# A change to a kernel

A Trainium2 kernel in raw Bass. Each change is traced through the code before it is run; then its result is given, and at the end why.

## The inputs

The reference program's inputs, by name, type and shape:

~~~text
x: float32 [32, 112, 512]
ctx_512: float32 [32, 375, 128]
L0_xattn_Wq: float32 [512, 512]
L0_xattn_Wkv_expand: float32 [1024, 128]
L0_xattn_Wout: float32 [512, 512]
L0_ffn_gate_w: float32 [8, 512]
L0_ffn_expert_fc1: float32 [8, 352, 512]
L0_ffn_expert_fc2: float32 [8, 352, 512]
L0_ffn_expert_proj: float32 [8, 512, 352]
L0_ffn_shared_fc1: float32 [1408, 512]
L0_ffn_shared_fc2: float32 [1408, 512]
L0_ffn_shared_proj: float32 [512, 1408]
L0_ffn_shared_gate_w: float32 [1, 512]
~~~

## The kernel

This version passes the check below. Parts that the changes do not touch are left out, as marked.

~~~python
from contextlib import ExitStack
import numpy as np
import concourse.bass as bass
from concourse import mybir
F32 = mybir.dt.float32
F32R = mybir.dt.float32r
I32 = mybir.dt.int32
ALU = mybir.AluOpType
ACT = mybir.ActivationFunctionType
AX = mybir.AxisListType
P = 128
SEQ = 112
C = 512
KC = C // P
HEADS = 16
HD = C // HEADS
LAT = 128
EXPERTS = 8
TB = 4
PEELED = 3
GT = TB * SEQ
JOB = 512
JT = JOB // P
FE = 352
F_CHUNKS = [(0, 128), (128, 128), (256, 96)]
FS = 1408
SC = FS // P
# ... lines 28 to 30 left out
def at_least(eng, sem, count):
    if isinstance(count, int) and count <= 0:
        return
    eng.wait_ge(sem, count)
# ... lines 35 to 44 left out
class Turns:
# ... lines 46 to 55 left out
    def nth(self, g, j, stage, part=0):
        if stage not in ("xT", "q", "k") and j < 0:
            g, j = g - 1, j + TB
        b = self.bank(stage, part)
        if isinstance(g, int):
            return sum(len(self.of(i, b)) for i in range(g)) + self.of(g, b).index((j, stage, part)) + 1
        all_of = [key for key, _, bank in TURNS if bank == b]
        return sum(len(self.of(i, b)) for i in range(PEELED)) + (g - PEELED) * len(all_of) + all_of.index((j, stage, part)) + 1
    def bank(self, stage, part=0):
        return next(bank for key, _, bank in TURNS if key[1:] == (stage, part))
def build_program(nc, x, ctxT, wq, wkv, wout, gates, w_experts, w_shared, out):
    NB = x.shape[0]
    NG = NB // TB
    NTOK = NB * SEQ
    NJOBS = (2 * NTOK + EXPERTS * (JOB - 1)) // JOB
    LIST = -(-NTOK // JOB) * JOB
    CHUNKS = LIST // JOB
    SLOTS = (EXPERTS - 1) * LIST + (NJOBS - EXPERTS + 1) * JOB
    SLOTS = max(SLOTS, EXPERTS * LIST)
    assert NB % TB == 0 and NG >= 6 and SLOTS % P == 0
    WJ = 2 * KC * FE + 3 * C
    WS = (2 * KC + 4) * P
    ctx = ExitStack()
    with ctx:
# ... lines 80 to 83 left out
        x1_dram = nc.dram_tensor("x1_dram", [NTOK, C], F32).ap()
        normed_dram = nc.dram_tensor("normed_dram", [NTOK, C], F32).ap()
        normedT_dram = nc.dram_tensor("normedT_dram", [NG, P, KC * GT], F32).ap()
        lists_dram = nc.dram_tensor("lists_dram", [SLOTS, 1], I32).ap()
        expert_out_dram = nc.dram_tensor("expert_out_dram", [NJOBS * JOB, C], F32).ap()
        route_dram = nc.dram_tensor("route_dram", [NG, SEQ, 7 * TB], F32).ap()
        psum = ctx.enter_context(nc.psum_tensor("psum", [P, 8, 512], F32))
        def bank(b, rows=P, cols=512):
            return psum[0:rows, b, 0:cols]
        ident = keep("ident", [P, P])
        jobs_i = keep("jobs_i", [1, 2 * NJOBS], I32)
        prefer = keep("prefer", [SEQ, TB, EXPERTS])
        moved = keep("moved", [SEQ, TB, EXPERTS])
        wj_raw = keep("wj_raw", [P, WJ])
# ... lines 98 to 100 left out
        wq_hi, wq_lo = sa("wq_hi", [P, KC, C], F32R), sa("wq_lo", [P, KC, C], F32R)
        wkv_hi, wkv_lo = sa("wkv_hi", [P, 2 * C], F32R), sa("wkv_lo", [P, 2 * C], F32R)
        wout_hi, wout_lo = sa("wout_hi", [P, KC, C], F32R), sa("wout_lo", [P, KC, C], F32R)
# ... lines 104 to 113 left out
        x_in = sa("x_in", [SEQ, TB, C])
        x_res = sa("x_res", [SEQ, 2, C])
        xn1 = sa("xn1", [SEQ, TB, C])
# ... lines 117 to 119 left out
        xT_hi, xT_lo = sa("xT_hi", [P, KC, GT], F32R), sa("xT_lo", [P, KC, GT], F32R)
        ctx_in = sa("ctx_in", [LAT, GT])
        ctx_hi, ctx_lo = sa("ctx_hi", [LAT, GT], F32R), sa("ctx_lo", [LAT, GT], F32R)
        qT, kT = sa("qT", [P, KC, GT]), sa("kT", [P, KC, GT])
        v_sb = sa("v_sb", [SEQ, 2, C])
# ... lines 125 to 134 left out
        x1 = sa("x1", [SEQ, 2, C])
        xn2 = sa("xn2", [SEQ, 2, C])
        xn2T = sa("xn2T", [P, 2, KC, SEQ])
        logits = sa("logits", [SEQ, TB, EXPERTS + 1])
        rt = {n: sa("rt_" + n, [SEQ, TB, EXPERTS]) for n in
              ("z", "e", "p", "eq", "w", "one1", "one2", "rest", "rank", "pick")}
        rt1 = {n: sa("rt1_" + n, [SEQ, TB]) for n in ("m", "s", "r", "w", "g", "ge", "g2")}
        route = sa("route", [SEQ, 7, TB])
        slots_i = sa("slots_i", [SEQ, 2, TB], I32)
        chosen = sa("chosen", [SEQ, TB + 1, EXPERTS])
        jb = {n: sa("jb_" + n, [SEQ, EXPERTS]) for n in ("total", "n", "end", "begin", "rows")}
        job_no = sa("job_no", [1, NJOBS, EXPERTS])
        job_w = sa("job_w", [1, NJOBS, EXPERTS])
        job_f = sa("job_f", [1, 4, NJOBS])
        wkv_raw = sa("wkv_raw", [P, 2 * C])
        phase_a.close()
# ... lines 151 to 156 stand in the diff
        job_ids = [sc(f"job_ids{i}", [P, JT], I32) for i in range(2)]
        xg = [sc(f"xg{i}", [P, JT, C]) for i in range(2)]
        gT_hi, gT_lo = sc("gT_hi", [P, KC, JOB], F32R), sc("gT_lo", [P, KC, JOB], F32R)
# ... lines 160 to 182 stand in the diff
            "ctx_loaded ctx_hi_made ctx_split "
            "stats1 rstd1_made xn1_ready stats2 rstd2_made xn2_ready "
            "smax_made max_made scores_done exp_done xT_hi_made attnT_hi_made attnT_split rinv_made rinv_spread "
            "router_z router_exp choice_step choice_ready slot_step slots_ready lists_stored ids_moved stat1_raw stat2_raw z_step "
            "route_stored table_step table_ready pow_step "
            "waits_over phase_a_done").split()
        S = {n: sem(n) for n in names}
        w_loaded = [sem(f"w_loaded{n}") for n in range(3)]
        x_loaded = [sem(f"x_loaded{j}") for j in range(TB)]
        xres_loaded = [sem(f"xres_loaded{i}") for i in range(2)]
        x1_stored = [sem(f"x1_stored{i}") for i in range(2)]
        xn2_stored = [sem(f"xn2_stored{i}") for i in range(2)]
        xn2T_stored = [sem(f"xn2T_stored{i}") for i in range(2)]
# ... lines 196 to 200 left out
        CN = ("wc_hi_made wc_split hc_hi_made hc_split gT_hi_made "
              "proj_c_done y_filled y_emptied y_stored phase_c_done").split()
# ... lines 203 to 205 left out
        BN = ("ws_hi_made ws_split nT_loaded nT_hi_made nT_split hs_hi_made "
              "hs_split proj_s_done shared_filled shared_added base_loaded route_b_loaded slot_b_step slot_b_made "
              "routed_added out_stored").split()
        S.update({n: sem(n) for n in BN})
        ws_loaded = [sem(f"ws_loaded{i}") for i in range(2)]
        routed_loaded = [sem(f"routed_loaded{i}") for i in range(2)]
        filled_b = {b: sem(f"filled_b{b}") for b in range(4, 8)}
# ... lines 213 to 225 left out
        def jobs(eng, body):
            pairs = (NJOBS - 2 - 3) // 2
            for n in range(3):
                body(n, n % 2)
            with eng.Fori(0, pairs) as i:
                body(2 * i + 3, 1)
                body(2 * i + 4, 0)
            for n in range(3 + 2 * pairs, NJOBS):
                body(n, n % 2)
        def last_job(n):
            return isinstance(n, int) and n == NJOBS - 1
        def is_job(n):
            return not isinstance(n, int) or n < NJOBS
# ... lines 239 to 241 left out
        def nth_b(g, i):
            return g * (6 if i % 2 == 0 else 5) + i // 2 + 1
        def wait_h_c(eng, n, i):
            eng.wait_ge(emptied_c[JOB_TURNS["h2"][i]], nth_c(n, "h2", i))
        def wait_h_s(eng, g, i):
            eng.wait_ge(emptied_b[5 + 2 * (i % 2)], nth_b(g, i))
# ... lines 248 to 256 left out
        WEIGHTS = [(wkv, wkv_raw[:, :], wkv_hi[:, :], wkv_lo[:, :])]
        for n, (w, hi, lo) in enumerate(((wq, wq_hi, wq_lo), (wout, wout_hi, wout_lo))):
            WEIGHTS.append((w, wj_raw[:, n * KC * C:(n + 1) * KC * C],
                            hi[:, :, :].rearrange("p k n -> p (k n)"), lo[:, :, :].rearrange("p k n -> p (k n)")))
        def wait_filled(eng, g, j, stage, part=0):
            eng.wait_ge(filled[turns.bank(stage, part)], nth(g, j, stage, part))
        def wait_emptied(eng, g, j, stage, part=0):
            eng.wait_ge(emptied[turns.bank(stage, part)], nth(g, j, stage, part))
# ... lines 265 to 273 left out
        def settled(eng):
            eng.sem_inc(S["waits_over"], 1)
        def is_first(g):
            return isinstance(g, int) and g == 0
# ... lines 278 to 283 left out
        def _(sp):
# ... lines 285 to 296 left out
            sp.dma_start(wj_raw[:, :], w_experts[0]).then_inc(wjraw_loaded[0], 16)
            def body(g):
                if before(g, NG - 1):
                    sp.wait_ge(S["ctx_split"], g + 1)
                    sp.dma_start(ctx_in[:, :], ctxT[bass.ds(g + 1, 1)].rearrange("a p n -> (a p) n")).then_inc(S["ctx_loaded"], 16)
                for j in range(TB):
                    t = g * TB + j
                    if there(g, j, 2):
                        wait_emptied(sp, g, j, "proj")
                        sp.dma_start(x1_rows[bass.ds(t - 2, 1)].rearrange("a s c -> (a s) c"),
                                     x1[:, j % 2, :]).then_inc(x1_stored[j % 2], 16)
                    if there(g, j, 0):
                        sp.dma_start(x_res[:, j % 2, :],
                                     x[bass.ds(t, 1)].rearrange("a s c -> (a s) c")).then_inc(xres_loaded[j % 2], 16)
                    if there(g, j, 3):
                        sp.wait_ge(S["xn2_ready"], t - 2)
                        sp.dma_start(normed_rows[bass.ds(t - 3, 1)].rearrange("a s c -> (a s) c"),
# ... lines 314 to 316 left out
                        sp.dma_start(normedT_dram[bass.ds(g3, 1)].rearrange("a p (k b s) -> (a p) k b s", k=KC, b=TB)[:, :, j3, :],
                                     xn2T[:, (j + 1) % 2, :, :]).then_inc(xn2T_stored[(j + 1) % 2], 16)
                    if before(g, NG - 2):
                        sp.wait_ge(S["xn1_ready"], t + TB + 1)
                        sp.dma_start(x_in[:, j, :],
                                     x[bass.ds(t + 2 * TB, 1)].rearrange("a s c -> (a s) c")).then_inc(x_loaded[j], 16)
                if routes(g):
                    sp.wait_ge(S["slots_ready"], g - 1)
                    sp.dma_start(route_dram[bass.ds(g - 2, 1)].rearrange("a s c -> (a s) c"),
                                 route[:, :, :].rearrange("s f b -> s (f b)")).then_inc(S["route_stored"], 16)
            groups(sp, body, 2)
            for i in range(2):
                sp.wait_ge(x1_stored[i], 16 * NB // 2)
                sp.wait_ge(xn2_stored[i], 16 * NB // 2)
                sp.wait_ge(xn2T_stored[i], 16 * NB // 2)
            sp.wait_ge(S["route_stored"], 16 * NG)
            sp.wait_ge(wjraw_loaded[0], 16)
            sp.wait_ge(S["gates_loaded"], 16)
            sp.sem_inc(S["phase_a_done"], 1)
            lists_of = lists_dram.rearrange("(r p j) a -> r p (j a)", p=P, j=JT)
            rows_of = expert_out_dram.rearrange("(r p j) c -> r p (j c)", p=P, j=JT)
# ... lines 338 to 343 stand in the diff
                settled(sp)
                row = sp.value_load(jobs_i[0:1, bass.ds(n + NJOBS, 1)], min_val=0, max_val=SLOTS // JOB - 1)
                sp.dma_start(job_ids[p][:, :], lists_of[bass.ds(row, 1)].rearrange("a p j -> (a p) j")).then_inc(ids_loaded[p], 16)
            def load_weights(n, p):
                if not (isinstance(n, int) and n < 2):
                    sp.wait_ge(S["wc_split"], 2 * (n - 1))
                settled(sp)
                expert = sp.value_load(jobs_i[0:1, bass.ds(n, 1)], min_val=0, max_val=EXPERTS - 1)
                sp.dma_start(wj_raws[p][:, :], w_experts[bass.ds(expert, 1)].rearrange("a p n -> (a p) n")).then_inc(wjraw_loaded[p], 16)
            load_ids(0, 0)
            load_ids(1, 1)
            load_weights(1, 1)
            def job_body(n, p):
# ... lines 357 to 378 stand in the diff
                    sp.dma_start(out_rows[bass.ds(g - 1, 1)].rearrange("a s b c -> (a s) b c"), base[:, :, :]).then_inc(S["out_stored"], 16)
# ... lines 380 to 390 stand in the diff
            sp.wait_ge(S["shared_added"], TB * NG)
            sp.dma_start(out_rows[NG - 1], base[:, :, :]).then_inc(S["out_stored"], 16)
            sp.wait_ge(S["out_stored"], 16 * NG)
        @block.tensor
        def _(pe):
            def product(out_ap, pairs):
                n, last = 0, 3 * len(pairs) - 1
                for (ah, al), (bh, bl) in pairs:
                    for u, v in ((ah, bh), (ah, bl), (al, bh)):
                        mm = pe.matmul(out_ap, u, v, start=(n == 0), stop=(n == last))
                        n += 1
                return mm
            def take(g, j, stage, part=0):
                count = nth(g, j, stage, part) - 1
                b = turns.bank(stage, part)
                at_least(pe, emptied[b], count)
                return b
            def front(g):
                pe.wait_ge(S["xn1_ready"], (g + 1) * TB)
                for half in ((0, 1), (2, 3)):
# ... lines 411 to 415 left out
                    if is_first(g):
                        pe.wait_ge(S["w_split"], 1)
                    pe.wait_ge(S["ctx_split"], g + 1)
                    for m in half:
                        b, cols = take(g, -1, "k", m), slice(m * P, (m + 1) * P)
                        product(bank(b, P, GT), [((wkv_hi[:, cols], wkv_lo[:, cols]), (ctx_hi[:, :], ctx_lo[:, :]))]).then_inc(filled[b], 1)
                if is_first(g):
# ... lines 423 to 425 left out
                for m in range(KC):
                    b, cols = take(g, -1, "q", m), slice(m * P, (m + 1) * P)
                    product(bank(b, P, GT), [((wq_hi[:, k, cols], wq_lo[:, k, cols]), (xT_hi[:, k, :], xT_lo[:, k, :]))
                                             for k in range(KC)]).then_inc(filled[b], 1)
            def step(g, j):
                t = g * TB + j
                tok = slice(j * SEQ, (j + 1) * SEQ)
                if there(g, j, 0):
                    def masks(i):
                        if not (is_first(g) and j == 0):
# ... lines 436 to 438 left out
                    if is_first(g) and j == 0:
# ... lines 440 to 479 left out
                if there(g, j, 0):
                    b = take(g, j, "value")
                    product(bank(b, SEQ), [((ctx_hi[:, tok], ctx_lo[:, tok]), (wkv_hi[:, C:2 * C], wkv_lo[:, C:2 * C]))]).then_inc(filled[b], 1)
# ... lines 483 to 488 left out
                if there(g, j, 2):
                    if is_first(g):
# ... lines 491 to 495 left out
                if there(g, j, 3):
                    if is_first(g):
# ... lines 498 to 521 left out
            pe.sem_inc(S["phase_a_done"], 1)
            def take_c(n, stage, i):
                b = JOB_TURNS[stage][i]
                at_least(pe, emptied_c[b], nth_c(n, stage, i) - 1)
                return b
            def tokens(n, p, ks):
                for k in ks:
                    if k == 0:
                        pe.wait_ge(gathered[p], times(16 * JT, n, p))
                    b = take_c(n, "xT", k)
                    for j in range(JT):
                        mm = pe.transpose(psum[:, b, j * P:(j + 1) * P], xg[p][:, j, k * P:(k + 1) * P], ident[:, :])
                    mm.then_inc(filled_c[b], 1)
            def hidden(n, p, i):
                at, rows = F_CHUNKS[i]
                for c, stage in enumerate(("h1", "h2")):
                    b = take_c(n, stage, i)
                    pairs = []
                    for k in range(KC):
                        cols = slice(c * KC * FE + k * FE + at, c * KC * FE + k * FE + at + rows)
                        pairs.append(((wj_hi[p][:, cols], wj_lo[p][:, cols]), (gT_hi[:, k, :], gT_lo[:, k, :])))
                    product(bank(b, rows, JOB), pairs).then_inc(filled_c[b], 1)
            def project(n, p, i):
                rows = F_CHUNKS[i][1]
                pe.wait_ge(S["hc_split"], 3 * n + i + 1)
                if i == 0:
                    pe.wait_ge(S["wc_split"], 2 * (n + 1))
                    at_least(pe, S["y_emptied"], JT * n)
                cols = slice(2 * KC * FE + i * C, 2 * KC * FE + (i + 1) * C)
                w_hi, w_lo = wj_hi[p][0:rows, cols], wj_lo[p][0:rows, cols]
                for j in range(JT):
                    tok = slice(j * P, (j + 1) * P)
                    a_hi, a_lo = hc_hi[0:rows, i, tok], hc_lo[0:rows, i, tok]
                    for q, (u, v) in enumerate(((a_hi, w_hi), (a_hi, w_lo), (a_lo, w_hi))):
                        mm = pe.matmul(bank(j), u, v, start=(i == 0 and q == 0), stop=(i == 2 and q == 2))
                mm.then_inc(S["y_filled" if i == 2 else "proj_c_done"], 1)
            def job_body(n, p):
                for k in range(KC):
                    pe.wait_ge(emptied_c[JOB_TURNS["xT"][k]], nth_c(n, "xT", k))
                pe.wait_ge(S["wc_split"], 2 * n + 1)
                hidden(n, p, 0)
                hidden(n, p, 1)
                project(n, p, 0)
                hidden(n, p, 2)
                if not last_job(n):
                    tokens(n + 1, 1 - p, (0, 1))
                project(n, p, 1)
                if not last_job(n):
                    tokens(n + 1, 1 - p, (2, 3))
# ... lines 571 to 577 stand in the diff
                    pe.wait_ge(S["ws_split"], i + 1)
                if i == 0:
                    pe.wait_ge(S["nT_split"], KC * (g + 1))
                for c in range(2):
                    b = 4 + 2 * (i % 2) + c
                    at_least(pe, emptied_b[b], nth_b(g, i) - 1)
# ... lines 584 to 596 stand in the diff
                    for q, (u, v) in enumerate(((a_hi, w_hi), (a_hi, w_lo), (a_lo, w_hi))):
                        mm = pe.matmul(bank(j, SEQ), u, v, start=(i == 0 and q == 0), stop=(i == SC - 1 and q == 2))
                mm.then_inc(S["proj_s_done"], 1)
            def shared_body(g):
                hidden_s(g, 0)
                for i in range(1, SC):
                    hidden_s(g, i)
                    project_s(g, i - 1)
                project_s(g, SC - 1)
            shared_groups(pe, shared_body)
        @block.scalar
        def _(act):
            def weights_hi(n):
                act.wait_ge(w_loaded[n], 16)
                act.activation(WEIGHTS[n][2], WEIGHTS[n][1], ACT.Copy).then_inc(S["w_hi_made"], 1)
            for n in range(3):
                weights_hi(n)
            def body(g):
                if there(g, -1, 0):
                    def evacuate(stage, dst, m):
                        b = turns.bank(stage, m)
                        wait_filled(act, g, -1, stage, m)
                        act.activation(dst[:, m, :], bank(b, P, GT), ACT.Copy).then_inc(emptied[b], 1)
                    if not is_first(g):
                        wait_filled(act, g - 1, -1, "q", 3)
                        act.wait_ge(S["scores_done"], 2 * g * TB)
                    for half in ((0, 1), (2, 3)):
                        for k in half:
                            wait_filled(act, g, -1, "xT", k)
                            act.activation(xT_hi[:, k, :], bank(turns.bank("xT", k), P, GT), ACT.Copy).then_inc(S["xT_hi_made"], 1)
# ... lines 627 to 630 left out
                for j in range(TB):
# ... lines 632 to 636 left out
                    if there(g, j, 1):
# ... lines 638 to 640 left out
                        act.activation(rinv_wide[:, :, :], rinv[:, :].unsqueeze(2).to_broadcast([SEQ, HEADS, HD]), ACT.Copy).then_inc(S["rinv_spread"], 1)
# ... lines 642 to 645 left out
                        act.activation(rinvT[:, :], bank(b, P, GT), ACT.Copy).then_inc(emptied[b], 1)
                        for i in range(4):
                            b = turns.bank("probsT", i)
                            wait_filled(act, g, j, "probsT", i)
                            act.activation(probsT[:, 4 * i:4 * i + 4, :].rearrange("s h q -> s (h q)"), bank(b, SEQ, GT), ACT.Copy).then_inc(emptied[b], 1)
                    if there(g, j, 0):
                        at_least(act, S["rinv_made"], t - 1)
# ... lines 653 to 660 left out
                    if there(g, j, 1):
# ... lines 662 to 664 left out
                        act.activation(aT_hi[:, (j + 1) % 2, :, :].rearrange("p k s -> p (k s)"), attnT[:, :], ACT.Copy).then_inc(S["attnT_hi_made"], 1)
            groups(act, body, 0)
            act.wait_ge(S["exp_done"], 2 * NB)
            act.sem_inc(S["phase_a_done"], 1)
            def tokens_hi(n, ks):
                for k in ks:
                    if k == 0 and not (isinstance(n, int) and n == 0):
                        act.wait_ge(filled_c[5], nth_c(n - 1, "h2", 2))
                    b = JOB_TURNS["xT"][k]
                    act.wait_ge(filled_c[b], nth_c(n, "xT", k))
                    act.activation(gT_hi[:, k, :], bank(b), ACT.Copy).then_inc(S["gT_hi_made"], 1)
            def silu_c_of(n, i):
                rows = F_CHUNKS[i][1]
                b = JOB_TURNS["h1"][i]
                if not (isinstance(n, int) and n == 0):
                    wait_h_c(act, n - 1, i)
                act.wait_ge(filled_c[b], nth_c(n, "h1", i))
                act.activation(silu_c[0:rows, i, :], bank(b, rows), ACT.Silu).then_inc(emptied_c[b], 1)
            def h_hi_of(n, i):
                rows = F_CHUNKS[i][1]
                if not (isinstance(n, int) and n == 0):
# ... lines 686 to 691 stand in the diff
                silu_c_of(n, 1)
                h_hi_of(n, 1)
                silu_c_of(n, 2)
                if not last_job(n):
                    tokens_hi(n + 1, (0, 1))
# ... lines 697 to 702 stand in the diff
                for j in range(2):
                    act.activation(y_c[:, j, :], bank(j), ACT.Copy).then_inc(S["y_emptied"], 1)
            act.wait_ge(S["phase_a_done"], 5)
            act.wait_ge(wjraw_loaded[0], 16)
            for part in W_PARTS:
                act.activation(wj_hi[0][:, part], wj_raw[:, part], ACT.Copy).then_inc(S["wc_hi_made"], 1)
            tokens_hi(0, range(KC))
# ... lines 710 to 725 stand in the diff
                    act.activation(silu_s[:, :], bank(b, P, GT), ACT.Silu).then_inc(emptied_b[b], 1)
# ... lines 727 to 742 stand in the diff
            pool.memset(ident[:, :], 0.0).then_inc(S["pow_step"], 1)
            pool.memset(mask_f[:, :], 0.0).then_inc(S["pow_step"], 1)
            pool.memset(before_f[:, :], 1.0).then_inc(S["pow_step"], 1)
            pool.memset(neg_half[:, :], -0.5).then_inc(S["consts_made"], 1)
            pool.memset(ones_f[:, :], 1.0).then_inc(S["consts_made"], 1)
            pool.memset(zero_ids[:, :], 0).then_inc(S["consts_made"], 1)
            pool.iota(token_id[:, :], pattern=[[SEQ, TB]], base=0, channel_multiplier=1).then_inc(S["consts_made"], 1)
            pool.wait_ge(S["pow_step"], 3)
            pool.affine_select(out=ident[:, :], in_=ident[:, :], compare_op=ALU.not_equal, fill=1.0, base=0,
                               pattern=[[-1, P]], channel_multiplier=1).then_inc(S["consts_made"], 1)
            pool.affine_select(out=mask_f[:, :], in_=mask_f[:, :], compare_op=ALU.is_ge, fill=MASKED, base=0,
                               pattern=[[0, TB], [-1, SEQ]], channel_multiplier=1).then_inc(S["consts_made"], 1)
            pool.affine_select(out=before_f[:, :], in_=before_f[:, :], compare_op=ALU.is_gt, fill=0.0, base=0,
# ... lines 756 to 758 left out
            def inverse_root(mv, rs, slot, stats_sem, made_sem, n):
                at_least(pool, S[made_sem], 2 * n - 2)
# ... lines 761 to 765 left out
            def split_context(g):
                if not is_first(g):
# ... lines 768 to 772 left out
                pool.tensor_tensor(ctx_lo[:, :], ctx_in[:, :], ctx_hi[:, :].bitcast(F32), ALU.subtract).then_inc(S["ctx_split"], 1)
# ... lines 774 to 776 left out
            def body(g):
# ... lines 778 to 785 left out
                if routes(g):
# ... lines 787 to 790 left out
                    for c in range(2):
                        for b in range(TB):
                            pool.indirect_dma_start(out=lists_dram, out_offset=bass.IndirectOffsetOnAxis(ap=slots_i[:, c, b:b + 1], axis=0),
# ... lines 794 to 796 left out
                    pool.tensor_scalar(token_id[:, :], token_id[:, :], float(GT), 1.0, ALU.add, ALU.mult).then_inc(S["ids_moved"], 1)
                    pool.wait_ge(S["ids_moved"], g - 1)
            groups(pool, body, 1)
            pool.sem_inc(S["phase_a_done"], 1)
            pool.wait_ge(S["phase_a_done"], 5)
            def split_hi(n, p):
                pool.wait_ge(wjraw_loaded[p], times(16, n, p))
                if not (isinstance(n, int) and n < 2):
                    pool.wait_ge(S["y_filled"], n - 1)
# ... lines 806 to 808 left out
                for part in W_PARTS:
                    pool.tensor_scalar(wj_hi[p][:, part], wj_raws[p][:, part], 1.0, 0.0, ALU.mult, ALU.add).then_inc(S["wc_hi_made"], 1)
            def gather(n, p):
# ... lines 812 to 815 left out
                pool.wait_ge(ids_loaded[p], times(16, n, p))
                settled(pool)
                for j in range(JT):
                    pool.indirect_dma_start(out=xg[p][:, j, :], out_offset=None, in_=normed_dram,
                                            in_offset=bass.IndirectOffsetOnAxis(ap=job_ids[p][:, j:j + 1], axis=0)).then_inc(gathered[p], 16)
            gather(0, 0)
            gather(1, 1)
            def job_body(n, p):
                if not last_job(n):
                    split_hi(n + 1, 1 - p)
                if is_job(n + 2):
                    gather(n + 2, p)
            jobs(pool, job_body)
# ... lines 829 to 835 stand in the diff
                    pool.wait_ge(S["slot_b_made"], g + 1)
                    settled(pool)
                    for c in range(2):
                        pool.indirect_dma_start(out=routed[:, b % 2, c, :], out_offset=None, in_=expert_out_dram,
                                                in_offset=bass.IndirectOffsetOnAxis(ap=slot_b[:, c, b:b + 1], axis=0)).then_inc(routed_loaded[b % 2], 16)
            shared_groups(pool, shared_body)
        @block.vector
        def _(dve):
            dve.wait_ge(S["consts_made"], 7)
            dve.tensor_copy(ident_r[:, :], ident[0:SEQ, 0:SEQ]).then_inc(S["consts_copied"], 1)
            dve.tensor_copy(mask_r[:, :], mask_f[:, :]).then_inc(S["consts_copied"], 1)
            for e in range(EXPERTS):
                dve.memset(prefer[:, :, e:e + 1], float(EXPERTS - e)).then_inc(S["consts_copied"], 1)
                dve.memset(list_at[:, :, e:e + 1], float(e * LIST)).then_inc(S["consts_copied"], 1)
            dve.memset(chosen[:, :, :], 0.0).then_inc(S["consts_copied"], 1)
            for n in range(NJOBS):
                dve.memset(job_no[:, n, :], float(n)).then_inc(S["consts_copied"], 1)
            CONSTS = 2 + 2 * EXPERTS + 1 + NJOBS
            def stats(src, stat, mv, slot, raw_sem, done_sem, n):
                at_least(dve, S[done_sem], n - 1)
# ... lines 856 to 859 left out
            def normalise(dst, src, mv, rs, slot):
                return dve.tensor_scalar(dst, src, mv[:, slot, 0:1], rs[:, slot, 1:2], ALU.subtract, ALU.mult)
            def stats1(j, n, loads):
                at_least(dve, S["xn1_ready"], n - 2)
# ... lines 864 to 868 left out
            def weights_lo(n):
                _, raw, hi, lo = WEIGHTS[n]
                dve.wait_ge(S["w_hi_made"], n + 1)
                dve.tensor_tensor(lo, raw, hi.bitcast(F32), ALU.subtract).then_inc(S["w_split"], 1)
# ... lines 873 to 883 left out
            def front(g):
                for k in range(KC):
                    b = turns.bank("xT", k)
                    dve.wait_ge(S["xT_hi_made"], g * KC + k + 1)
                    dve.tensor_tensor(xT_lo[:, k, :], bank(b, P, GT), xT_hi[:, k, :].bitcast(F32), ALU.subtract).then_inc(emptied[b], 1)
            def step(g, j):
# ... lines 890 to 906 left out
                if there(g, j, 0):
                    for i in range(2):
                        dve.wait_ge(S["scores_done"], 2 * t + i + 1)
                        scores = psum[0:SEQ, 2 * i:2 * i + 2, 0:GT].rearrange("s r (m k) -> s r m k", m=4)
# ... lines 911 to 913 left out
                if there(g, j, 1):
                    at_least(dve, S["attnT_split"], t - 1)
# ... lines 916 to 918 left out
                    dve.tensor_tensor(attnT[:, :], bank(b, P, GT), rinvT[:, :], ALU.mult).then_inc(emptied[b], 1)
# ... lines 920 to 923 left out
                if there(g, j, 3):
# ... lines 925 to 929 left out
                    dve.tensor_copy(xn2T[:, (j + 1) % 2, :, :].rearrange("p k s -> p (k s)"), bank(b, P, GT)).then_inc(emptied[b], 1)
# ... lines 931 to 936 left out
                if there(g, j, 2):
# ... lines 938 to 940 left out
                    at_least(dve, S["xn2_ready"], t - 3)
# ... lines 942 to 944 left out
                if there(g, j, 3):
                    at_least(dve, S["router_z"], 2 * (g - 1) if j < 3 else 2 * g)
# ... lines 947 to 949 left out
                if j == 2 and routes(g):
                    b = turns.bank("rank")
                    wait_filled(dve, g, j, "rank")
                    at_least(dve, S["slot_step"], (g - 2) * SLOT_STEPS)
# ... lines 954 to 958 left out
                if there(g, j, 1):
                    dve.wait_ge(S["attnT_hi_made"], t)
                    hi = aT_hi[:, (j + 1) % 2, :, :].rearrange("p k s -> p (k s)")
                    dve.tensor_tensor(aT_lo[:, (j + 1) % 2, :, :].rearrange("p k s -> p (k s)"), attnT[:, :],
                                      hi.bitcast(F32), ALU.subtract).then_inc(S["attnT_split"], 1)
# ... lines 964 to 973 left out
            def route_z(g):
# ... lines 975 to 977 left out
                dve.tensor_tensor(rt["z"][:, :, :], logits[:, :, 0:EXPERTS], spread(rt1["m"][:, :]), ALU.subtract).then_inc(S["router_z"], 1)
                dve.tensor_copy(rt1["g"][:, :], logits[:, :, EXPERTS]).then_inc(S["router_z"], 1)
            CHOICE_STEPS = (10, 11)
            def choose(g, half):
# ... lines 982 to 986 left out
                at_least(dve, S["choice_ready"], g - 1)
# ... lines 988 to 1013 left out
            def place(g):
# ... lines 1015 to 1023 left out
                dve.sem_inc(S["slots_ready"], 1)
# ... lines 1025 to 1041 left out
            link(dve.tensor_tensor(jb["begin"][:, :], jb["end"][:, :], jb["n"][:, :], ALU.subtract))
            job_shape = [1, NJOBS, EXPERTS]
# ... lines 1044 to 1049 left out
            link(dve.tensor_tensor(job_f[:, 2, :], job_no[:, :, 0], job_f[:, 1, :], ALU.subtract))
# ... lines 1051 to 1053 left out
            for b in range(TB):
                link(dve.tensor_tensor(moved[:, b, :], jb["rows"][:, :], list_at[:, b, :], ALU.subtract))
            link(dve.tensor_copy(jobs_i[:, 0:NJOBS], job_f[:, 0, :]))
            link(dve.tensor_copy(jobs_i[:, NJOBS:2 * NJOBS], job_f[:, 2, :]))
            dve.sem_inc(S["table_ready"], 1)
            dve.sem_inc(S["phase_a_done"], 1)
            def tokens_lo(n, ks):
                for k in ks:
                    b = JOB_TURNS["xT"][k]
                    dve.wait_ge(S["gT_hi_made"], KC * n + k + 1)
                    dve.tensor_tensor(gT_lo[:, k, :], bank(b), gT_hi[:, k, :].bitcast(F32), ALU.subtract).then_inc(emptied_c[b], 1)
            def h_of(n, i):
                rows = F_CHUNKS[i][1]
                b = JOB_TURNS["h2"][i]
                at_least(dve, S["hc_split"], 3 * (n - 1) + i + 1)
                dve.wait_ge(emptied_c[JOB_TURNS["h1"][i]], nth_c(n, "h1", i))
                dve.wait_ge(filled_c[b], nth_c(n, "h2", i))
                dve.tensor_tensor(h_c[0:rows, i, :], bank(b, rows), silu_c[0:rows, i, :], ALU.mult).then_inc(emptied_c[b], 1)
            def h_lo_of(n, i):
                rows = F_CHUNKS[i][1]
                dve.wait_ge(S["hc_hi_made"], 3 * n + i + 1)
                dve.tensor_tensor(hc_lo[0:rows, i, :], h_c[0:rows, i, :], hc_hi[0:rows, i, :].bitcast(F32), ALU.subtract).then_inc(S["hc_split"], 1)
            def split_lo(n, p, part):
# ... lines 1077 to 1082 stand in the diff
                    h_lo_of(n, i)
                    if not last_job(n):
                        split_lo(n + 1, 1 - p, i)
                h_of(n, 2)
                if not last_job(n):
                    tokens_lo(n + 1, (0, 1))
# ... lines 1089 to 1094 stand in the diff
                for j in range(2, JT):
                    dve.tensor_copy(y_c[:, j, :], bank(j)).then_inc(S["y_emptied"], 1)
            dve.wait_ge(S["phase_a_done"], 5)
            split_lo(0, 0, 0)
            split_lo(0, 0, 1)
            tokens_lo(0, range(KC))
# ... lines 1101 to 1125 stand in the diff
                        link, count = chain("slot_b_step", 8 * g)
                        for c in range(2):
                            link(dve.tensor_tensor(hit[:, :, :], prefer[:, :, :], spread(route_b[:, (5 + c) * TB:(6 + c) * TB]), ALU.is_equal))
                            link(dve.tensor_tensor(hit[:, :, :], hit[:, :, :], moved[:, :, :], ALU.mult))
                            link(dve.tensor_reduce(shift[:, :], hit[:, :, :], AX.X, ALU.add))
                            link(dve.tensor_tensor(place_f[:, c, :], route_b[:, (3 + c) * TB:(4 + c) * TB], shift[:, :], ALU.add))
                        dve.tensor_copy(slot_b[:, :, :], place_f[:, :, :]).then_inc(S["slot_b_made"], 1)
                    if 4 <= i < 4 + TB:
                        b = i - 4
                        dve.wait_ge(S["base_loaded"], 16 * (g + 1))
                        dve.wait_ge(routed_loaded[b % 2], 32 * (2 * g + b // 2 + 1))
                        for c in range(2):
                            dve.scalar_tensor_tensor(base[:, b, :], routed[:, b % 2, c, :], route_b[:, c * TB + b:c * TB + b + 1], base[:, b, :],
                                                     ALU.mult, ALU.add).then_inc(S["routed_added"], 1)
                            dve.wait_ge(S["routed_added"], 2 * (TB * g + b) + c + 1)
                if not (isinstance(g, int) and g == NG - 1):
                    split_nT_lo(g + 1)
                dve.wait_ge(S["proj_s_done"], SC * (g + 1))
# ... lines 1144 to 1152 stand in the diff
    return np.ascontiguousarray(w.reshape(k, w.shape[0] // k, w.shape[1]).transpose(1, 0, 2).reshape(w.shape[0] // k, -1))
def lay_out(x, ctx_512, L0_xattn_Wq, L0_xattn_Wkv_expand, L0_xattn_Wout, L0_ffn_gate_w, L0_ffn_expert_fc1,
            L0_ffn_expert_fc2, L0_ffn_expert_proj, L0_ffn_shared_fc1, L0_ffn_shared_fc2, L0_ffn_shared_proj,
            L0_ffn_shared_gate_w):
    f = [np.asarray(a) for a in (x, ctx_512, L0_xattn_Wq, L0_xattn_Wkv_expand, L0_xattn_Wout, L0_ffn_gate_w,
                                 L0_ffn_expert_fc1, L0_ffn_expert_fc2, L0_ffn_expert_proj, L0_ffn_shared_fc1,
                                 L0_ffn_shared_fc2, L0_ffn_shared_proj, L0_ffn_shared_gate_w)]
    x, ctx, wq, wkv, wout, gate, e1, e2, ep, s1, s2, sp, sg = f
    nb = x.shape[0]
    ctxT = np.ascontiguousarray(ctx[:, :SEQ].reshape(nb // TB, TB * SEQ, LAT).transpose(0, 2, 1))
    gates = chunked(np.concatenate([gate, sg], 0).T, KC)
    w_experts = np.zeros((EXPERTS, P, 2 * KC * FE + 3 * C), x.dtype)
    for e in range(EXPERTS):
        w_experts[e, :, 0:KC * FE] = chunked(e1[e].T, KC)
        w_experts[e, :, KC * FE:2 * KC * FE] = chunked(e2[e].T, KC)
        for i, (at, n) in enumerate(F_CHUNKS):
            w_experts[e, :n, 2 * KC * FE + i * C:2 * KC * FE + (i + 1) * C] = ep[e].T[at:at + n]
    w_shared = np.zeros((SC, P, (2 * KC + 4) * P), x.dtype)
    for i in range(SC):
        rows = slice(i * P, (i + 1) * P)
        w_shared[i, :, 0:KC * P] = chunked(s1[rows].T, KC)
        w_shared[i, :, KC * P:2 * KC * P] = chunked(s2[rows].T, KC)
        w_shared[i, :, 2 * KC * P:] = sp.T[rows]
    return {"x": np.ascontiguousarray(x), "ctxT": ctxT, "wq": chunked(wq.T, KC), "wkv": np.ascontiguousarray(wkv.T),
            "wout": chunked(wout.T, KC), "gates": gates, "w_experts": w_experts, "w_shared": w_shared}
def kernel(**inputs):
# ... lines 1179 to 1183 left out
    for name in _INS:
        arrays["in_" + name] = laid[name]
        args.append(nc.dram_tensor("in_" + name, laid[name].shape, mybir.dt.from_np(laid[name].dtype), kind="ExternalInput").ap())
    args.append(nc.dram_tensor("out_x", laid["x"].shape, F32, kind="ExternalOutput").ap())
# ... lines 1188 to 1190 left out
~~~

## The check

Each version is built for the chip and then run in the instruction-level simulator with its race detector on. The run must end, and the outputs must be finite and agree with the reference within bounds. A version can fail by a data race, a semaphore race, a deadlock, NaN or inf, wrong values, a read of memory that it has not written, or a refusal by the build. The simulator fills memory that was never written with NaN and refuses most reads of bytes that still belong to an earlier tile.

## Change 1, to the kernel above

~~~diff
--- before.py
+++ after.py
@@ -151,6 +151,7 @@
         phase_c = ExitStack()
         def sc(name, shape, dt=F32):
             return phase_c.enter_context(nc.sbuf_tensor(name, shape, dt))
+        y_c = sc("y_c", [P, JT, C])
         wj_raws = [wj_raw, sc("wj_raw1", [P, WJ])]
         wj_hi = [sc(f"wj_hi{i}", [P, WJ], F32R) for i in range(2)]
         wj_lo = [sc(f"wj_lo{i}", [P, WJ], F32R) for i in range(2)]
@@ -160,23 +161,24 @@
         silu_c = sc("silu_c", [P, 3, JOB])
         h_c = sc("h_c", [P, 3, JOB])
         hc_hi, hc_lo = sc("hc_hi", [P, 3, JOB], F32R), sc("hc_lo", [P, 3, JOB], F32R)
-        y_c = sc("y_c", [P, JT, C])
         phase_c.close()
         phase_b = ExitStack()
         def sb(name, shape, dt=F32):
             return phase_b.enter_context(nc.sbuf_tensor(name, shape, dt))
-        ws_hi, ws_lo = sb("ws_hi", [P, SC, WS], F32R), sb("ws_lo", [P, SC, WS], F32R)
-        nT_in = sb("nT_in", [P, KC * GT])
-        nT_hi, nT_lo = sb("nT_hi", [P, KC, GT], F32R), sb("nT_lo", [P, KC, GT], F32R)
+        base = sb("base", [SEQ, TB, C])
+        ws_rest = [sb(n, [P, SC - 1, WS], F32R) for n in ("ws_hi", "ws_lo")]
         silu_s = sb("silu_s", [P, GT])
         h_s = sb("h_s", [P, GT])
         hs_hi, hs_lo = sb("hs_hi", [P, 2, GT], F32R), sb("hs_lo", [P, 2, GT], F32R)
-        base = sb("base", [SEQ, TB, C])
         routed = sb("routed", [SEQ, 2, 2, C])
         route_b = sb("route_b", [SEQ, 7 * TB])
         hit, shift = sb("hit", [SEQ, TB, EXPERTS]), sb("shift", [SEQ, TB])
         place_f = sb("place_f", [SEQ, 2, TB])
         slot_b = sb("slot_b", [SEQ, 2, TB], I32)
+        ws_first = [sb(n, [P, WS], F32R) for n in ("ws_hi0", "ws_lo0")]
+        nT_in = sb("nT_in", [P, KC * GT])
+        nT_hi, nT_lo = sb("nT_hi", [P, KC, GT], F32R), sb("nT_lo", [P, KC, GT], F32R)
+        ws_hi, ws_lo = [[ws_first[part][:, :]] + [ws_rest[part][:, i, :] for i in range(SC - 1)] for part in range(2)]
         phase_b.close()
         names = (
             "w_hi_made w_split gates_loaded consts_made consts_copied lists_zeroed "
@@ -338,6 +340,10 @@
             sp.wait_ge(S["table_ready"], 1)
             sp.wait_ge(S["lists_stored"], 16 * 2 * TB * NG)
             sp.wait_ge(S["phase_a_done"], 5)
+            def load_group(g):
+                if not is_first(g):
+                    sp.wait_ge(S["nT_split"], KC * g)
+                sp.dma_start(nT_in[:, :], normedT_dram[bass.ds(g, 1)].rearrange("a p n -> (a p) n")).then_inc(S["nT_loaded"], 16)
             def load_ids(n, p):
                 if not (isinstance(n, int) and n < 2):
                     sp.wait_ge(gathered[p], times(16 * JT, n - 2, p))
@@ -357,22 +363,19 @@
                 if is_job(n + 2):
                     load_ids(n + 2, p)
                     load_weights(n + 2, p)
+                if last_job(n):
+                    sp.wait_ge(S["wc_split"], 2 * NJOBS)
+                    for i in range(2):
+                        sp.dma_start(wj_raw[:, i * WS:(i + 1) * WS], w_shared[i]).then_inc(ws_loaded[i], 16)
+                    load_group(0)
                 sp.wait_ge(S["y_emptied"], JT * (n + 1))
                 sp.dma_start(rows_of[bass.ds(n, 1)].rearrange("a p n -> (a p) n"),
                              y_c[:, :, :].rearrange("p j c -> p (j c)")).then_inc(S["y_stored"], 16)
             jobs(sp, job_body)
             sp.wait_ge(S["y_stored"], 16 * NJOBS)
-            sp.wait_ge(S["wc_split"], 2 * NJOBS)
-            for i in range(2):
-                sp.dma_start(wj_raw[:, i * WS:(i + 1) * WS], w_shared[i]).then_inc(ws_loaded[i], 16)
-            sp.sem_inc(S["phase_c_done"], 1)
-            sp.wait_ge(S["phase_c_done"], 5)
+            sp.wait_ge(S["phase_c_done"], 4)
             out_rows = out.rearrange("(g b) s c -> g s b c", b=TB)
             x1_groups = x1_dram.rearrange("(g b s) c -> g s b c", b=TB, s=SEQ)
-            def load_group(g):
-                if not is_first(g):
-                    sp.wait_ge(S["nT_split"], KC * g)
-                sp.dma_start(nT_in[:, :], normedT_dram[bass.ds(g, 1)].rearrange("a p n -> (a p) n")).then_inc(S["nT_loaded"], 16)
             def load_base(g):
                 if not is_first(g):
                     sp.wait_ge(S["shared_added"], TB * g)
@@ -380,11 +383,11 @@
                     sp.wait_ge(S["out_stored"], 16 * g)
                 sp.dma_start(base[:, :, :], x1_groups[bass.ds(g, 1)].rearrange("a s b c -> (a s) b c")).then_inc(S["base_loaded"], 16)
                 sp.dma_start(route_b[:, :], route_dram[bass.ds(g, 1)].rearrange("a s n -> (a s) n")).then_inc(S["route_b_loaded"], 16)
-            load_group(0)
-            load_base(0)
             for i in range(2, SC):
                 sp.wait_ge(S["ws_split"], i - 1)
                 sp.dma_start(wj_raw[:, (i % 2) * WS:(i % 2 + 1) * WS], w_shared[i]).then_inc(ws_loaded[i % 2], 16)
+                if i == 2:
+                    load_base(0)
             with sp.Fori(1, NG) as g:
                 load_group(g)
                 load_base(g)
@@ -571,7 +574,7 @@
                 project(n, p, 2)
             tokens(0, 0, range(KC))
             jobs(pe, job_body)
-            pe.wait_ge(S["y_emptied"], JT * NJOBS)
+            pe.wait_ge(S["y_filled"], NJOBS)
             pe.sem_inc(S["phase_c_done"], 1)
             def hidden_s(g, i):
                 if is_first(g):
@@ -584,13 +587,16 @@
                     pairs = []
                     for k in range(KC):
                         cols = slice((c * KC + k) * P, (c * KC + k + 1) * P)
-                        pairs.append(((ws_hi[:, i, cols], ws_lo[:, i, cols]), (nT_hi[:, k, :], nT_lo[:, k, :])))
+                        pairs.append(((ws_hi[i][:, cols], ws_lo[i][:, cols]), (nT_hi[:, k, :], nT_lo[:, k, :])))
                     product(bank(b, P, GT), pairs).then_inc(filled_b[b], 1)
             def project_s(g, i):
                 pe.wait_ge(S["hs_split"], SC * g + i + 1)
                 if i == 0:
-                    at_least(pe, S["shared_added"], TB * g)
-                w_hi, w_lo = ws_hi[:, i, 2 * KC * P:WS], ws_lo[:, i, 2 * KC * P:WS]
+                    if is_first(g):
+                        pe.wait_ge(S["y_emptied"], JT * NJOBS)
+                    else:
+                        pe.wait_ge(S["shared_added"], TB * g)
+                w_hi, w_lo = ws_hi[i][:, 2 * KC * P:WS], ws_lo[i][:, 2 * KC * P:WS]
                 for j in range(TB):
                     tok = slice(j * SEQ, (j + 1) * SEQ)
                     a_hi, a_lo = hs_hi[:, i % 2, tok], hs_lo[:, i % 2, tok]
@@ -686,6 +692,16 @@
                     act.wait_ge(S["y_filled"], n)
                 wait_h_c(act, n, i)
                 act.activation(hc_hi[0:rows, i, :], h_c[0:rows, i, :], ACT.Copy).then_inc(S["hc_hi_made"], 1)
+            def split_ws_hi(i):
+                act.wait_ge(ws_loaded[i % 2], 16 * (i // 2 + 1))
+                act.activation(ws_hi[i], wj_raw[:, (i % 2) * WS:(i % 2 + 1) * WS], ACT.Copy).then_inc(S["ws_hi_made"], 1)
+            def split_nT_hi(g):
+                for k in range(KC):
+                    if k == 0:
+                        if not is_first(g):
+                            act.wait_ge(filled_b[5], nth_b(g - 1, SC - 1))
+                        act.wait_ge(S["nT_loaded"], 16 * (g + 1))
+                    act.activation(nT_hi[:, k, :], nT_in[:, k * GT:(k + 1) * GT], ACT.Copy).then_inc(S["nT_hi_made"], 1)
             def job_body(n, p):
                 silu_c_of(n, 0)
                 h_hi_of(n, 0)
@@ -697,6 +713,9 @@
                 h_hi_of(n, 2)
                 if not last_job(n):
                     tokens_hi(n + 1, (2, 3))
+                if last_job(n):
+                    split_ws_hi(0)
+                    split_nT_hi(0)
                 if not (isinstance(n, int) and n == 0):
                     act.wait_ge(S["y_stored"], 16 * n)
                 act.wait_ge(S["y_filled"], n + 1)
@@ -710,16 +729,11 @@
             jobs(act, job_body)
             act.wait_ge(S["y_emptied"], JT * NJOBS)
             act.sem_inc(S["phase_c_done"], 1)
-            def split_nT_hi(g):
-                for k in range(KC):
-                    if k == 0:
-                        if not is_first(g):
-                            act.wait_ge(filled_b[5], nth_b(g - 1, SC - 1))
-                        act.wait_ge(S["nT_loaded"], 16 * (g + 1))
-                    act.activation(nT_hi[:, k, :], nT_in[:, k * GT:(k + 1) * GT], ACT.Copy).then_inc(S["nT_hi_made"], 1)
             def shared_body(g):
                 for i in range(SC):
                     b = 4 + 2 * (i % 2)
+                    if is_first(g) and i + 1 < SC:
+                        split_ws_hi(i + 1)
                     if not (is_first(g) and i == 0):
                         wait_h_s(act, *((g, i - 1) if i else (g - 1, SC - 1)))
                     act.wait_ge(filled_b[b], nth_b(g, i))
@@ -727,16 +741,9 @@
                     at_least(act, S["proj_s_done"], SC * g + i - 1)
                     wait_h_s(act, g, i)
                     act.activation(hs_hi[:, i % 2, :], h_s[:, :], ACT.Copy).then_inc(S["hs_hi_made"], 1)
-                    if is_first(g) and i + 1 < SC:
-                        split_ws_hi(i + 1)
                 if not (isinstance(g, int) and g == NG - 1):
                     split_nT_hi(g + 1)
-            def split_ws_hi(i):
-                act.wait_ge(ws_loaded[i % 2], 16 * (i // 2 + 1))
-                act.activation(ws_hi[:, i, :], wj_raw[:, (i % 2) * WS:(i % 2 + 1) * WS], ACT.Copy).then_inc(S["ws_hi_made"], 1)
-            act.wait_ge(S["phase_c_done"], 5)
-            split_ws_hi(0)
-            split_nT_hi(0)
+            act.wait_ge(S["phase_c_done"], 4)
             shared_groups(act, shared_body)
         @block.gpsimd
         def _(pool):
@@ -829,7 +836,8 @@
             for n in (NJOBS - 2, NJOBS - 1):
                 pool.wait_ge(gathered[n % 2], times(16 * JT, n, n % 2))
             pool.sem_inc(S["phase_c_done"], 1)
-            pool.wait_ge(S["phase_c_done"], 5)
+            pool.wait_ge(S["phase_c_done"], 4)
+            pool.wait_ge(S["y_stored"], 16 * NJOBS)
             def shared_body(g):
                 for b in range(TB):
                     at_least(pool, S["routed_added"], 2 * (TB * g + b - 1))
@@ -1077,6 +1085,14 @@
                 dve.wait_ge(S["wc_hi_made"], 2 * n + part + 1)
                 cols = W_PARTS[part]
                 dve.tensor_tensor(wj_lo[p][:, cols], wj_raws[p][:, cols], wj_hi[p][:, cols].bitcast(F32), ALU.subtract).then_inc(S["wc_split"], 1)
+            def split_ws_lo(i):
+                raw = wj_raw[:, (i % 2) * WS:(i % 2 + 1) * WS]
+                dve.wait_ge(S["ws_hi_made"], i + 1)
+                dve.tensor_tensor(ws_lo[i], raw, ws_hi[i].bitcast(F32), ALU.subtract).then_inc(S["ws_split"], 1)
+            def split_nT_lo(g):
+                for k in range(KC):
+                    dve.wait_ge(S["nT_hi_made"], KC * g + k + 1)
+                    dve.tensor_tensor(nT_lo[:, k, :], nT_in[:, k * GT:(k + 1) * GT], nT_hi[:, k, :].bitcast(F32), ALU.subtract).then_inc(S["nT_split"], 1)
             def job_body(n, p):
                 for i in range(2):
                     h_of(n, i)
@@ -1089,6 +1105,9 @@
                 h_lo_of(n, 2)
                 if not last_job(n):
                     tokens_lo(n + 1, (2, 3))
+                if last_job(n):
+                    split_ws_lo(0)
+                    split_nT_lo(0)
                 if not (isinstance(n, int) and n == 0):
                     dve.wait_ge(S["y_stored"], 16 * n)
                 dve.wait_ge(S["y_filled"], n + 1)
@@ -1101,25 +1120,17 @@
             jobs(dve, job_body)
             dve.wait_ge(S["y_emptied"], JT * NJOBS)
             dve.sem_inc(S["phase_c_done"], 1)
-            def split_ws_lo(i):
-                raw = wj_raw[:, (i % 2) * WS:(i % 2 + 1) * WS]
-                dve.wait_ge(S["ws_hi_made"], i + 1)
-                dve.tensor_tensor(ws_lo[:, i, :], raw, ws_hi[:, i, :].bitcast(F32), ALU.subtract).then_inc(S["ws_split"], 1)
-            def split_nT_lo(g):
-                for k in range(KC):
-                    dve.wait_ge(S["nT_hi_made"], KC * g + k + 1)
-                    dve.tensor_tensor(nT_lo[:, k, :], nT_in[:, k * GT:(k + 1) * GT], nT_hi[:, k, :].bitcast(F32), ALU.subtract).then_inc(S["nT_split"], 1)
             def shared_body(g):
                 for i in range(SC):
                     b = 5 + 2 * (i % 2)
+                    if is_first(g) and i + 1 < SC:
+                        split_ws_lo(i + 1)
                     at_least(dve, S["hs_split"], SC * g + i)
                     dve.wait_ge(emptied_b[b - 1], nth_b(g, i))
                     dve.wait_ge(filled_b[b], nth_b(g, i))
                     dve.tensor_tensor(h_s[:, :], bank(b, P, GT), silu_s[:, :], ALU.mult).then_inc(emptied_b[b], 1)
                     dve.wait_ge(S["hs_hi_made"], SC * g + i + 1)
                     dve.tensor_tensor(hs_lo[:, i % 2, :], h_s[:, :], hs_hi[:, i % 2, :].bitcast(F32), ALU.subtract).then_inc(S["hs_split"], 1)
-                    if is_first(g) and i + 1 < SC:
-                        split_ws_lo(i + 1)
                     if i == 1:
                         at_least(dve, S["routed_added"], 2 * TB * g)
                         dve.wait_ge(S["route_b_loaded"], 16 * (g + 1))
@@ -1144,9 +1155,7 @@
                 for b in range(TB):
                     dve.scalar_tensor_tensor(base[:, b, :], bank(b, SEQ), route_b[:, 2 * TB + b:2 * TB + b + 1], base[:, b, :],
                                              ALU.mult, ALU.add).then_inc(S["shared_added"], 1)
-            dve.wait_ge(S["phase_c_done"], 5)
-            split_ws_lo(0)
-            split_nT_lo(0)
+            dve.wait_ge(S["phase_c_done"], 4)
             shared_groups(dve, shared_body)
 _INS = ["x", "ctxT", "wq", "wkv", "wout", "gates", "w_experts", "w_shared"]
 def chunked(w, k):
~~~

### Trace

1. The hunks in order.
- `y_c` moves to the front of phase C.
- Phase B is reordered: `base` first, `ws_rest` with SC-1 blocks, small buffers, then `ws_first`, `nT_in`, `nT_hi`, `nT_lo`. `ws_hi`/`ws_lo` become lists.
- sync: `load_group` moves earlier. The loads of `w_shared[0..1]` and group 0 move into the last job. `phase_c_done` goes from 5 to 4. `load_base(0)` moves into the i == 2 trip.
- tensor: waits `y_filled` instead of `y_emptied`; `project_s(0, 0)` gains the `y_emptied` wait; list indexing.
- scalar: `split_ws_hi(0)` and `split_nT_hi(0)` move into the last job; `split_ws_hi(i + 1)` comes before the Silu.
- gpsimd: 4 plus a wait on `y_stored`.
- vector: `split_ws_lo(0)` and `split_nT_lo(0)` move into the last job; later splits move earlier in the step.

2. Early weight load over `wj_raw`. The last job waits `S["wc_split"], 2 * NJOBS`. Each job's weights give two increments, so all raw weights, both halves, have been split. `split_lo` follows `wc_hi_made`, so the hi copies have read them too. 2 * WS = 3072 columns fit in WJ = 4352. This closes.

3. Can the wait be met in time? Job NJOBS-1's weights are split by `split_lo(n + 1, 1 - p, i)` inside job NJOBS-2. The last job is always a Python int, because `range(3 + 2 * pairs, NJOBS)` holds the tail of at least two jobs. So `last_job` fires once, and no later work of the last job is needed by this wait. No cycle.

4. Space and aliasing. Phase A, then C, then B open and close one after another, so C and B reuse the same region. Early writes make exact offsets matter. Phase C, bytes per partition from the region's start:
- `y_c` 4*512*4 = 8192, ends 8192.
- `wj_raw1` 4352*4 = 17408, ends 25600.
- `wj_hi` two, 34816, ends 60416; `wj_lo` two, ends 95232.
- `job_ids` two of 16, ends 95264.
- `xg` two of 8192, ends 111648; `gT_hi`, `gT_lo`, ends 128032.
- `silu_c` 6144, ends 134176; `h_c` ends 140320; `hc_hi` ends 146464; `hc_lo` ends 152608.

5. Phase B in the new order, WS = 12*128 = 1536, 6144 bytes a block:
- `base` 8192, ends 8192, exactly over `y_c`.
- `ws_rest` two of 10*6144 = 61440, ends 131072.
- `silu_s` 1792, ends 132864; `h_s` ends 134656.
- `hs_hi`, `hs_lo` 3584 each, ends 141824.
- `routed` 2*2*512*4 = 8192, ends 150016.
- `route_b` 112, `hit` 128, `shift` 16, `place_f` 32, `slot_b` 32, ends 150336.
- `ws_hi0` 150336 to 156480; `ws_lo0` to 162624; `nT_in` to 169792; `nT_hi` to 176960; `nT_lo` to 184128.
The phase total is the same as before the change, so no new space demand arises. But does `ws_hi0` lie past phase C, as its early use needs? Phase C ends at 152608 and `ws_hi0` begins at 150336. It covers the last 2272 bytes of `hc_lo`. Rounding the few small buffers up to 32 bytes moves both ends by 32 and leaves the overlap.

6. Which part of `hc_lo`? It starts at 146464 with 2048 bytes per chunk. The overlap begins at its offset 3872, so it takes the last 224 bytes of chunk 1 and all of chunk 2 (4096 to 6144). `ws_lo0` and the nT buffers start beyond 152608 and are clear of phase C.

7. Is the early write of `ws_hi0` ordered with `hc_lo`? scalar in the last job N = NJOBS-1: `h_hi_of(n, 2)` increments `hc_hi_made` to 3N+3, then `split_ws_hi(0)` waits `ws_loaded[0]` at 16 and writes all of `ws_hi[0]`. Only after that comes `act.wait_ge(S["y_filled"], n + 1)`.
vector: `h_lo_of(n, 2)` waits `hc_hi_made` at 3N+3 and writes `hc_lo[0:96, 2, :]`, incrementing `hc_split` to 3N+3.
tensor: `project(n, p, 2)` waits that `hc_split` and reads `hc_lo[0:rows, 2, tok]`, ending in `y_filled`.
So the same increment that releases the vector write stands directly before the scalar overwrite.

8. Could `ws_loaded[0]` supply the order? Its DMA is issued after `wc_split` reaches 2*NJOBS and after sync's earlier work, which includes `y_emptied` at JT*N from the previous job. None of those follows the last job's `hc_split` or `y_filled`. The load can land during the last job. `wait_h_c(act, n, i)` covers `h_c` having been made, not vector's later chunk 2 write or tensor's later `hc_lo` reads. No path closes it: vector's `hc_lo` write and tensor's `hc_lo` read are both unordered with the scalar write. The chunk 1 tail is also read by `project(n, p, 1)`, with no wait for it on scalar.

9. Layout assumption. This takes the allocator to hand out addresses in order from the freed point. The `y_c`/`base` move to the front rests on the same order, and a downward order would give the same offsets mirrored. The helper allocations of the phase are all printed in the diff and context.

10. Remaining phase B buffers. `ws_rest`, `silu_s`, `h_s`, `hs_*` are written after `phase_c_done` at 4, which comes from tensor, scalar, gpsimd and vector. Tensor adds after `y_filled` NJOBS, when the product reads have ended. This closes. `base` over `y_c`: sync waits `y_stored` at 16*NJOBS before `load_base(0)`. Closed. `routed` at 141824 to 150016 lies over `hc_*`, gated by the same 4.

11. PSUM. `hidden_s(0, 0)` uses banks 4 and 5 while `y_c` copies read banks 0 to 3, so they are different banks. `project_s(0, 0)` writes banks 0 to 3 after `y_emptied` at JT*NJOBS. Closed.

12. The reordered splits. At step i scalar waits for load i+1, whose DMA waits `ws_split` at i, met by `split_ws_lo(i - 1)`, which vector issued at step i-2 (or in the last job for 0). For i = 1, load 2 needs `ws_split` 1, from the last job. Sync reaches it after `y_stored`, which needs only the final `y_c` copies. For i = 10 no split is issued. No cycle.

13. Weighing. The run should progress without deadlock, and list indexing gives legal APs of the same shape. The fault is 2272 bytes: `ws_hi0` shares memory with `hc_lo` chunk 2, and scalar overwrites it with nothing ordering it after vector's write or tensor's read. Wrong expert outputs could follow, but the missing order is there on every schedule, so the race detector is forecast to report a data race first.

Verdict before the run: it fails with a data race (chance of passing: 6 in 100).

### Result

The version failed with a data race.

~~~text
RaceCondition: Single-core race (core 0)
WRITE(ws_hi0) without proper synchronization with prior op READ(hc_lo) which is PE instruction #5745, but this WRITE is only synchronized with PE instructions through #5733.
Prior Instruction I-4025 :  PE Matmult out=[dt.float32@psum_set+1536:[[4096, 128], [1, 512]]] in=[dt.float32r@wj_hi0_set+3328:[[4352, 128], [1, 512]], dt.float32r@hc_lo_set+896:[[1536, 128], [1, 128]]] start_tensor_calc=False stop_tensor_calc=False tile_size=(128, 128) tile_position=(0, 0)  update:S[proj_c_done]++1
Current Instruction I-6915 : ACT Activation wait:S[ws_loaded0]>=16 out=[dt.float32r@ws_hi0_set:[[1536, 128], [1, 1536]]] in=[dt.float32@wj_raw_set:[[4352, 128], [1, 1536]], 0, 1, 0] func=ActivationFunctionType.Copy  update:S[ws_hi_made]++1
~~~

## Trying a fix

Steps 5 to 8 found it: the write is `split_ws_hi(0)`, waiting only for `ws_loaded0`; the read is `project(n, p, 1)` at `hc_lo` +896, chunk 1's tail, PE #5745, beyond #5733. A buffer already finished with must end phase C; moving `xg` there costs no space.

~~~diff
--- before.py
+++ after.py
@@ -157,9 +157,9 @@
         wj_lo = [sc(f"wj_lo{i}", [P, WJ], F32R) for i in range(2)]
         job_ids = [sc(f"job_ids{i}", [P, JT], I32) for i in range(2)]
-        xg = [sc(f"xg{i}", [P, JT, C]) for i in range(2)]
         gT_hi, gT_lo = sc("gT_hi", [P, KC, JOB], F32R), sc("gT_lo", [P, KC, JOB], F32R)
         silu_c = sc("silu_c", [P, 3, JOB])
         h_c = sc("h_c", [P, 3, JOB])
         hc_hi, hc_lo = sc("hc_hi", [P, 3, JOB], F32R), sc("hc_lo", [P, 3, JOB], F32R)
+        xg = [sc(f"xg{i}", [P, JT, C]) for i in range(2)]
         phase_c.close()
         phase_b = ExitStack()
~~~

`hc_lo` now ends at 136224, and `ws_hi0` covers only the last 2272 bytes of `xg1`. Both `xg` buffers are last read by transposes whose `filled_c` counts scalar awaits in `tokens_hi`, before `split_ws_hi(0)`; those transposes follow `gathered`. Phase totals stay equal, and `routed` over `xg` waits for `phase_c_done`. The remaining risk is a second fault hidden behind the first, such as an early write or a wait in left-out lines; it seems small. Chance of passing: 88 in 100.

The patched version passed the check.

The pass confirms that `xg` may end phase C with `ws_hi0` over the last 2272 bytes of `xg1`; the patched version was not run on a chip. The patch cures the fault and gives up neither overlap nor any part of the change. "A buffer already finished with must end phase C" is too strong: scalar could instead wait for `y_filled` at `n + 1` before `split_ws_hi(0)`, which gives up overlap.

## Why change 1 failed

The rule comes from the code and the message: when buffers share bytes and different engines use them, a semaphore path must lead from the last reads and writes of the old buffer to the write of the new one. Before the change, scalar's wait for `phase_c_done` at 5 stood ahead of this write. The Trainium skill's architecture page calls unsynchronised concurrent access a real hazard, so a chip could multiply by overwritten data (not run).

The trace in hindsight. The forecast was right. Steps 5 to 8 decided it: the overlap by addition, then the missing wait. Step 8's closing remark on the chunk 1 tail is the access the message names. Step 13 narrows it wrongly: "The fault is 2272 bytes: `ws_hi0` shares memory with `hc_lo` chunk 2"; chunk 2 accounts for 2048 of them and chunk 1 for 224, as step 6 had. Step 9 rested on a guess about the allocator's order, which the named pair now supports. The patched version leaves the loads, splits and waits of steps 2, 3, 11 and 12 unchanged, so its pass supports their closing as far as the simulator checks.

To carry over. When a write is moved ahead of the barrier between two phases that reuse memory, add up both layouts in bytes and, for each old buffer under the new one, find the wait that orders its last reads and writes before the moved write.
